# A change to a kernel

A Trainium2 kernel in raw Bass. Each change is traced through the code before it is run; then its result is given, and at the end why.

## The inputs

From the reference program:

~~~python
kernel_name = 'mk_xattn_ffn_d2_seqx_r4_0da4d4'
~~~

The reference program's inputs, by name, type and shape:

~~~text
x: float32 [16, 112, 256]
ctx_1024: float32 [16, 375, 256]
L0_xattn_Wqkv: float32 [256, 768]
L0_xattn_bqkv: float32 [768]
L0_xattn_Wqkv_aux: float32 [256, 768]
L0_xattn_bqkv_aux: float32 [768]
L0_xattn_Wo: float32 [256, 256]
L0_xattn_bo: float32 [256]
L0_xattn_g: float32 [16]
L0_ffn_W1: float32 [8, 256, 512]
L0_ffn_b1: float32 [8, 512]
L0_ffn_W2: float32 [8, 512, 256]
L0_ffn_b2: float32 [8, 256]
L0_ffn_Wr: float32 [256, 8]
L0_ffn_br: float32 [8]
L1_xattn_Wk: float32 [256, 256]
L1_xattn_Wv: float32 [256, 256]
L1_xattn_bv: float32 [256]
L1_xattn_Wq: float32 [256, 256]
L1_xattn_bq: float32 [256]
L1_xattn_Wo: float32 [256, 256]
L1_xattn_bo: float32 [256]
L1_ffn_Wg: float32 [256, 16]
L1_ffn_w1: float32 [16, 256, 1024]
L1_ffn_w2: float32 [16, 1024, 256]
~~~

## The kernel

This version passes the check below. Parts that the changes do not touch are left out, as marked.

~~~python
from contextlib import ExitStack
import concourse.bass as bass
from concourse import mybir
F32 = mybir.dt.float32
BF16 = mybir.dt.bfloat16
I32 = mybir.dt.int32
ALU = mybir.AluOpType
ACT = mybir.ActivationFunctionType
AX = mybir.AxisListType.X
B, T, D = 16, 112, 256
S = 375
H, DH = 16, 16
KC, NC = 125, 3
CHUNKS = ((0, 128), (128, 128), (256, S - 256))
KV = S + T
EPS = 1e-5
TERMS_Q = (0, 0, 1, 0, 2, 1)
TERMS_K = (0, 1, 0, 2, 0, 1)
NT = len(TERMS_Q)
QK = NT * DH
ROWS = QK + 6
HG = 4
P = 128
E0, F0 = 8, 512
# ... lines 25 to 29 left out
REGION = N + P
ROW0 = D + 1
ROW1 = 2 * D + 2
FIRST = 6
assert (B - 1 - FIRST) // 2 * 2 == E0
class Item:
    def __init__(self, i, c, n, unroll=2):
# ... lines 37 to 42 stand in the diff
        return Item(self.i, self.c + k, self.n, self.unroll)
    def number(self, per=1):
        return per * self.c if isinstance(self.i, int) else self.i * (self.unroll * per) + per * self.c
    def count(self, per=1, plus=0):
        const = per * self.c + plus
        assert const > (0 if self.looped() else -1)
        return const if isinstance(self.i, int) else self.i * (self.unroll * per) + const
    def looped(self):
        return not isinstance(self.i, int)
    def turn(self, per=16, plus=0, of=2):
        const = per * (self.c // of) + plus
        assert const > (0 if self.looped() else -1)
        return const if isinstance(self.i, int) else self.i * (self.unroll // of * per) + const
    def at(self):
        return bass.ds(self.number(), 1)
    def rows(self, size):
        return bass.ds(self.number(size), size)
    def real(self):
        return self.looped() or 0 <= self.c < self.n
def steps(engine, step, n, first, last, end, unroll=2):
# ... lines 63 to 65 left out
    with engine.Fori(0, loops) as i:
        for c in range(unroll):
            step(Item(i, first + c, n, unroll))
    for c in range(first + loops * unroll, end):
# ... lines 70 to 75 stand in the diff
    with ExitStack() as ctx:
        g = Shared()
        g.nc = nc
        def sb(name, shape, dt=F32, where=ctx):
            return where.enter_context(nc.sbuf_tensor(name, shape, dt))
        def sem(name):
            handle = nc.alloc_semaphore(name=name)
            if g.phase_sems is not None:
                g.phase_sems.append(handle)
            return handle
# ... lines 86 to 93 left out
        def dram(name, shape, dt=F32):
            return nc.dram_tensor(name, shape, dt, kind="Internal").ap()
        g.sb, g.sem, g.dram = sb, sem, dram
        g.psum = ctx.enter_context(nc.psum_tensor("psum", [P, 8, 512], F32))
        g.bank = [g.psum[:, k, :] for k in range(8)]
        g.xs = sb("xs", [T, B, D])
        g.ident = sb("ident", [P, P])
# ... lines 101 to 112 left out
        g.s_w0 = sem("experts0_loaded")
        g.s_zero = sem("sorted_cleared")
        g.acc = [sb(f"counts{p}", [T, E0], BF16) for p in range(2)]
# ... lines 116 to 122 stand in the diff
            g.ring1 = [sb(f"ring1_{k}", [P, 2, F1], F32, layer1) for k in range(4)]
            g.ring2 = [sb(f"ring2_{k}", [P, F1 // P, D], F32, layer1) for k in range(4)]
            g.s_ring1 = [sem(f"w1_loaded{k}") for k in range(4)]
            g.s_ring2 = [sem(f"w2_loaded{k}") for k in range(4)]
            phase(attention1, nc, a, out, g)
            phase(ffn1, nc, a, out, g)
def attention0(nc, a, g_):
    sem, dram, psum, bank, xs, ident, ident16 = g_.sem, g_.dram, g_.psum, g_.bank, g_.xs, g_.ident, g_.ident16
    neg_half, eps = g_.neg_half, g_.eps
    with ExitStack() as phase:
        def sb(name, shape, dt=F32):
            return g_.sb(name, shape, dt, phase)
# ... lines 135 to 141 stand in the diff
        c_wide = sb("c_wide", [T, D])
# ... lines 143 to 145 left out
        ln_rstd = sb("ln_rstd", [T, 2])
# ... lines 147 to 156 stand in the diff
        max_parts = sb("max_parts", [T, 2, 3, H], BF16)
        mt = sb("mt", [QK, T], BF16)
# ... lines 159 to 164 left out
        sides = normed[0:ROWS, :, :, :].rearrange("t g s d -> t (g s d)").bitcast(BF16)[:, 0:KV]
# ... lines 166 to 174 stand in the diff
            high_done rest_done mid_done low_done scored max_done msplit mt_mm mt_ready
            logits_mm exp_done pv_done pv_out turned_mm inverted scaled mixed_made mixed_mm mixed_ready wo_mm x1_ready
# ... lines 177 to 185 stand in the diff
        def _(sp):
            def load_context(n):
                rows = a["ctx_1024"][n.at()]
                whole = rows[:, 0:2 * P, :].rearrange("o (c k) d -> k (o c) d", k=P)
                sp.dma_start(ctx_in[n.parity][:, 0:2, :], whole).then_inc(s_ctx[n.parity], 16)
                sp.dma_start(ctx_in[n.parity][0:CHUNKS[2][1], 2, :], rows[:, 2 * P:S, :].rearrange("o k d -> k (o d)")).then_inc(s_ctx[n.parity], 16)
            sp.dma_start(xs[:, 0, :], a["x"][0]).then_inc(s["x0_loaded"], 16)
# ... lines 193 to 204 stand in the diff
            sp.dma_start(g_wide[:, :], g_row.broadcast_to((P, H))).then_inc(s["out_loaded"], 16)
            def load_output():
                bo = a["L0_xattn_bo"].rearrange("(o n) -> o n", o=1)
                sp.dma_start(wo[:, :, :], a["L0_xattn_Wo"].rearrange("(a p) n -> p a n", p=P)).then_inc(s["out_loaded"], 16)
                sp.dma_start(c_wide[:, :], bo.broadcast_to((T, D))).then_inc(s["out_loaded"], 16)
                sp.dma_start(r.w[:, :, :], a["L0_ffn_Wr"].rearrange("(k p) e -> p k e", p=P)).then_inc(r.own["loaded"], 16)
                sp.dma_start(r.bias[:, :], a["L0_ffn_br"].rearrange("(o e) -> o e", o=1).broadcast_to((T, E0))).then_inc(r.own["loaded"], 16)
                for o, name in enumerate(("L0_xattn_bqkv", "L0_xattn_bqkv_aux")):
                    row = a[name][2 * D:3 * D].rearrange("(o n) -> o n", o=1)
                    sp.dma_start(bv[o], row.broadcast_to((T, D))).then_inc(s["out_loaded"], 16)
# ... lines 215 to 222 stand in the diff
                empty = g_.empty[:, :].rearrange("p (o n) -> p o n", o=1).broadcast_to((P, 2 * per, ROW0))
                sp.dma_start(places[part], empty).then_inc(g_.s_zero, 16)
            def step(b):
                if not b.looped() and b.c == 0:
                    load_output()
                if (b + 1).real():
                    if not isinstance(b.i, int) or b.c >= 1:
# ... lines 230 to 275 stand in the diff
            def ln(b):
                pool.wait_ge(s["ln_mv_ready"], b.count(1, 1))
                nc.gpsimd.tensor_tensor(ln_rstd[:, 0:1], ln_mv[:, 1:2], eps[0:T, :], ALU.add).then_inc(s["ln_eps_ready"], 1)
# ... lines 279 to 304 left out
            def step(b):
# ... lines 306 to 309 left out
                if (b - 2).real():
                    if not b.looped() and b.c == 2:
# ... lines 312 to 327 stand in the diff
            def mixed_out(n, u):
                act.wait_ge(s["mixed_mm"], n.count(2, u + 1))
                if (n - 1).real():
# ... lines 331 to 338 stand in the diff
                    for k in range(16):
                        keys = T if k % 4 == 0 else CHUNKS[k % 4 - 1][1]
                        act.wait_ge(s["logits_mm"], n.count(16, k + 1))
                        act.wait_ge(s["pv_done"], n.count(16, max(k - 3, 0)))
                        src = bank[4 + k % 2][0:keys, 0:4 * T].rearrange("p (j q) -> p j q", j=4)
# ... lines 344 to 351 left out
                if b.real():
# ... lines 353 to 359 left out
                    for h in range(2):
                        nc.scalar.copy(ct[b.parity][:, h, :], bank[1 + h][:, 0:S]).then_inc(s["ct_ready"], 1)
                if (b - 4).real():
                    r.copy_in(act, b - 4)
                if (b - 2).real():
# ... lines 365 to 371 stand in the diff
                    act.wait_ge(s["v01_mm"], n.count(1, 1))
                    nc.scalar.copy(v[n.parity][:, 0:2, :, 0:DH],
                                   bank[0][:, :].rearrange("p (c h d) -> p c h d", c=2, h=H)).then_inc(s["v_ready"], 1)
                    act.wait_ge(s["v23_mm"], n.count(1, 1))
                    last_rows = CHUNKS[2][1]
                    nc.scalar.copy(v[n.parity][0:last_rows, 2, :, 0:DH],
                                   bank[1][0:last_rows, 0:D].rearrange("p (h d) -> p h d", h=H)).then_inc(s["v_ready"], 1)
                    nc.scalar.copy(v[n.parity][0:T, 3, :, 0:DH],
                                   bank[1][0:T, D:2 * D].rearrange("p (h d) -> p h d", h=H)).then_inc(s["v_ready"], 1)
                if (b - 3).real():
# ... lines 382 to 397 stand in the diff
                        act.wait_ge(s["g_limit"], 1)
                        for o, sign in enumerate((1.0, -1.0)):
# ... lines 400 to 410 stand in the diff
                if not b.looped() and b.c <= 2:
                    dve.wait_ge(s[f"x{b.c}_loaded"], 16)
                row = xs[:, b.at(), :].rearrange("t o d -> t (o d)")
# ... lines 414 to 419 left out
                    dve.wait_ge(s["xt_mm"], (b - 2).count(1, 1))
# ... lines 421 to 426 stand in the diff
                dve.wait_ge(s["g_exp"], 2)
                nc.vector.tensor_scalar(inv_gate[:, :, :], inv_gate[:, :, :], 1.0, None, ALU.add).then_inc(s["inv_gate_ready"], 1)
# ... lines 429 to 431 left out
                for o in range(2):
                    row = bv[o].rearrange("t (h d) -> t h d", h=H)
                    wide = gate[0:T, o, :].rearrange("t (h o) -> t h o", o=1).broadcast_to((T, H, DH))
# ... lines 435 to 441 left out
            def normalise(n, u):
# ... lines 443 to 449 left out
                nc.vector.tensor_tensor(normed[:, :, :, :].rearrange("t g s (j d) -> t (g s j) d", d=DH), turned[:, :, 0:DH],
                                        inv_sum[u][:, :].rearrange("t (k o) -> t k o", o=1).broadcast_to((T, H, DH)), ALU.mult).then_inc(s["scaled"], 1)
                dve.wait_ge(s["scaled"], n.count(2, u + 1))
# ... lines 453 to 465 stand in the diff
                    if (b - 2).real():
# ... lines 467 to 514 left out
                if (b - 3).real():
# ... lines 516 to 518 left out
                    row = xs[:, n.at(), :].rearrange("t o d -> t (o d)")
                    nc.vector.tensor_tensor(row, bank[1][0:T, 0:D], row, ALU.add).then_inc(s["x1_ready"], 1)
                if not b.looped() and b.c == 1:
# ... lines 522 to 531 stand in the diff
                    last = nc.tensor.transpose(bank[4][:, h * T:(h + 1) * T], bv_mix[:, h * P:(h + 1) * P], ident[0:T, 0:T])
# ... lines 533 to 537 left out
            def turn(n, u):
                pe.wait_ge(s["pv_out"], n.count(2, u + 1))
                for g in range(2):
                    for o in range(2):
                        k = 2 * g + o
                        last = nc.tensor.transpose(bank[6 + u][0:T, k * P:(k + 1) * P], pv[u][:, g, o, :], ident[:, :])
                last.then_inc(s["turned_mm"], 1)
            def turn_back(n, u):
                pe.wait_ge(s["mixed_made"], n.count(2, u + 1))
# ... lines 547 to 553 stand in the diff
                    if (n + 1).real():
                        pe.wait_ge(s["rest_done"], n.count(6, 12))
# ... lines 556 to 558 left out
                if k >= 2:
# ... lines 560 to 567 stand in the diff
                if k < 2 and (n - 2).real():
                    pe.wait_ge(*(r.logits_read(n - 2) if k == 0 else r.counts_read(n - 2)))
                if k >= 2:
                    pe.wait_ge(s["exp_done"], n.count(16, k - 1))
# ... lines 572 to 579 stand in the diff
                pe.wait_ge(s["exp_done"], n.count(16, k + 1))
                if k in (0, 8) and (n - 1).real():
                    pe.wait_ge(s["mixed_ready"], (n - 1).count(2, k // 8 + 1))
                keys, chunk, o = (T, 3, 0) if c == 0 else (CHUNKS[c - 1][1], c - 1, 1)
                for j in range(4):
                    h = 4 * g + j
                    col = (2 * (g % 2) + o) * T
# ... lines 587 to 589 left out
            def turn_context(b, h):
                for c, (lo, keys) in enumerate(CHUNKS):
                    last = nc.tensor.transpose(bank[1 + h][:, lo:lo + keys], ctx_in[b.parity][0:keys, c, h * P:(h + 1) * P],
                                               ident[0:keys, 0:keys])
# ... lines 594 to 600 stand in the diff
                if (b - 3).real():
# ... lines 602 to 611 stand in the diff
                        logits(b - 3, k)
# ... lines 613 to 673 left out
                if b.real():
                    pe.wait_ge(s["xt_ready"], b.count(1, 1))
                    pe.wait_ge(s["ct_ready"], b.count(2, 2))
# ... lines 677 to 689 stand in the diff
                        pe.wait_ge(s["v_ready"], (b - 1).count(3, 1))
# ... lines 691 to 693 left out
                if (b - 3).real():
# ... lines 695 to 699 left out
                        last = nc.tensor.matmul(bank[1][0:T, 0:D], mixed[:, h, :], wo[:, h, :], start=(h == 0), stop=(h == 1))
# ... lines 701 to 707 stand in the diff
    r = Shared()
    r.number = sb("number", [T, B])
    r.down = sb("down", [T, experts])
    r.before = sb("before", [T, T], BF16)
# ... lines 712 to 738 left out
    def choose(dve, n, bias=None):
# ... lines 740 to 756 left out
    def count(pe, n):
        pe.wait_ge(s["chosen"], n.count(1, 1))
        if (n - 1).real():
            pe.wait_ge(s["placing"], (n - 1).count(PLACING, 2))
        nc.tensor.matmul(counts, r.before[:, :], r.onehot[:, :], start=True, stop=False)
        nc.tensor.matmul(counts, r.ones[:, :], acc[n.parity][:, :], start=False, stop=True).then_inc(s["counted"], 1)
# ... lines 763 to 786 left out
    r.constants, r.choose, r.count, r.place_rows, r.place_done = constants, choose, count, place_rows, place_done
# ... lines 788 to 791 left out
def router0(nc, g, phase, turn_bank, count_bank):
    def sb(name, shape, dt=F32):
        return g.sb(f"r0_{name}", shape, dt, phase)
# ... lines 795 to 798 left out
    r.bias = sb("bias", [T, E0])
# ... lines 800 to 802 left out
    r.rows = [sb(f"rows{p}", [T, ROW0]) for p in range(2)]
# ... lines 804 to 830 left out
    def turn(pe, n, ident):
        pe.wait_ge(s["normed"], n.count(1, 1))
        for h in range(2):
            last = nc.tensor.transpose(turn_bank[:, h * T:(h + 1) * T], r.rows[n.parity][:, h * P:(h + 1) * P], ident[0:T, 0:T])
        last.then_inc(s["turned"], 1)
# ... lines 836 to 847 left out
    r.empty_rows, r.stats, r.rstd, r.norm, r.turn, r.copy_in, r.score = empty_rows, stats, rstd, norm, turn, copy_in, score
    return r
def ffn0(nc, a, g):
    bank = g.bank
    K2 = F0 // P
    with ExitStack() as phase:
        def sb(name, shape, dt=F32):
            return g.sb("f0_" + name, shape, dt, phase)
# ... lines 856 to 860 left out
# ... lines 861 to 866 stand in the diff
# ... lines 867 to 882 left out
# ... lines 883 to 889 stand in the diff
        def lay_out_pool(pool):
            for t, step, n in ((tile_no, 1, TILES), (edges, P, ROW_TILES), (regions, REGION, E0)):
                nc.gpsimd.iota(t[:, :], [[step, n]], base=0, channel_multiplier=0,
                               allow_small_or_imprecise_dtypes=True).then_inc(s["made"], 1)
# ... lines 894 to 902 left out
        def lay_out_pe(pe):
            pe.wait_ge(s["made"], 5)
            nc.tensor.matmul(bank[5][0:1, 0:E0], ones[:, :], g.acc[B % 2][:, :], start=True, stop=True).then_inc(s["summed"], 1)
# ... lines 906 to 930 left out
            pe.wait_ge(s["b1_loaded"], 16)
            nc.tensor.transpose(bank[6][:, 0:E0 * K2], b1_rows[:, :], g.ident[0:E0 * K2, 0:E0 * K2]).then_inc(s["b1_mm"], 1)
            pe.wait_ge(s["step"], TABLE)
# ... lines 934 to 939 stand in the diff
                at = engine.value_load(nexts_i[0:1, e:e + 1], min_val=0, max_val=E0 * REGION - P)
                engine.dma_start(g.sorted0[bass.ds(at, P), :], g.empty[:, :]).then_inc(s["padded"], 16)
        def lay_out_sp(sp):
            for n in ("Wq", "Wk", "Wo", "Wv"):
                loaded = s["qk_loaded"] if n in ("Wq", "Wk") else s["vo_loaded"]
                sp.dma_start(weights[n][:, :, :], a["L1_xattn_" + n].rearrange("(k p) d -> p k d", p=P)).then_inc(loaded, 16)
            pad(sp, range(0, E0 // 2))
            sp.wait_ge(s["padded"], 16 * E0)
# ... lines 948 to 953 stand in the diff
            act.wait_ge(s["biases_loaded"], 16 * 6)
            nc.scalar.copy(bv_wide[:, :, :], bv[:, :].rearrange("p (k o) -> p k o", o=1).broadcast_to((P, 2, T))).then_inc(s["setup_copy"], 1)
            act.wait_ge(s["setup_mm"], 4)
# ... lines 957 to 961 left out
        def lay_out_dve(dve):
            step = s["step"]
            vec = nc.vector
            def wide(t, rows, to):
# ... lines 966 to 971 left out
            vec.tensor_copy(nexts_i[:, :], nexts[:, :]).then_inc(s["nexts_ready"], 1)
# ... lines 973 to 1001 left out
            vec.tensor_copy(b1[:, :, :], bank[6][:, 0:E0 * K2].rearrange("p (e f) -> p e f", e=E0)).then_inc(s["b1_made"], 1)
            dve.wait_ge(s["b1_made"], 1)
            dve.wait_ge(s["setup_mm"], 5)
            vec.tensor_tensor(g.row[:, :], bank[4][0:T, 0:D], g.row[:, :], ALU.add).then_inc(s["row_made"], 1)
            dve.wait_ge(s["row_made"], 1)
        with ExitStack() as tiles:
# ... lines 1008 to 1012 left out
            up = [tb(f"t0_up{p}", [P, F0]) for p in range(2)]
# ... lines 1014 to 1019 left out
            with block:
# ... lines 1021 to 1026 left out
                            sp.sem_inc(s["sp_turns"], 1)
                            sp.wait_ge(s["index_ready"], (j - 2).count(1, 1))
                            sp.sem_inc(s["sp_turns"], 1)
# ... lines 1030 to 1033 left out
                    def step(j):
                        if (j + 2).real():
                            load(j + 2)
# ... lines 1037 to 1060 left out
                def _(act):
# ... lines 1062 to 1068 left out
                    def step(j):
                        if (j + 1).real():
                            copy_in(j + 1)
                        if (j - 1).real():
                            n = j - 1
                            e = act.value_load(owner_i[0:1, n.at()], min_val=0, max_val=E0 - 1)
                            act.wait_ge(s["back"], n.count(1, 1))
                            if (n - 2).real():
                                act.wait_ge(s["down"], (n - 2).count(1, 1))
                            for f in range(K2):
                                bias = b1[:, bass.ds(e, 1), f:f + 1].rearrange("p o f -> p (o f)")
                                nc.scalar.activation(hid[n.parity][:, f, :], bank[4 + n.parity][:, f * P:(f + 1) * P], ACT.Relu,
                                                     bias=bias).then_inc(s["back_copy"], 1)
# ... lines 1082 to 1089 left out
                            nc.vector.tensor_copy(up[j.parity][:, :], bank[j.parity][:, :]).then_inc(s["up_copy"], 1)
# ... lines 1091 to 1103 left out
                def _(pe):
# ... lines 1105 to 1113 left out
                    def step(j):
# ... lines 1115 to 1125 left out
                        if (j - 2).real():
                            n = j - 2
                            e = pe.value_load(owner_i[0:1, n.at()], min_val=0, max_val=E0 - 1)
                            pe.wait_ge(s["back_copy"], n.count(K2, K2))
                            if (n - 2).real():
# ... lines 1131 to 1137 stand in the diff
                            pe.wait_ge(s["up_copy"], n.count(1, 1))
                            if (n - 2).real():
                                pe.wait_ge(s["back_copy"], (n - 2).count(K2, K2))
# ... lines 1141 to 1144 left out
def attention1(nc, a, out, g):
    bank, xs, ident = g.bank, g.xs, g.ident
    with ExitStack() as phase:
        def sb(name, shape, dt=F32):
            return g.sb("a1_" + name, shape, dt, phase)
# ... lines 1150 to 1153 left out
        made = pair("made", [T, D])
# ... lines 1155 to 1160 left out
        ct = pair("ct", [P, 2, S])
# ... lines 1162 to 1171 left out
        rows = pair("rows", [T, ROW1])
# ... lines 1173 to 1176 left out
        with block:
            @block.sync
            def _(sp):
                def load_cin(b):
                    src = a["ctx_1024"][b.at()].rearrange("o (c k) d -> k (o c) d", k=KC)
# ... lines 1182 to 1185 left out
                        sp.sem_inc(s["sp_turns"], 1)
# ... lines 1187 to 1197 left out
                            sp.sem_inc(s["sp_turns"], 1)
# ... lines 1199 to 1203 left out
                            sp.sem_inc(s["sp_turns"], 1)
# ... lines 1205 to 1210 left out
                        sp.sem_inc(s["sp_turns"], 1)
# ... lines 1212 to 1228 left out
                def step(b):
                    if (b + 1).real():
                        ahead(b + 1)
                    if (b - 2).real():
                        rstd_of(pool, b - 2, 3, mv3, rstd3)
                    if (b - 4).real():
                        r.scatter(pool, b - 4, rows, g.sorted1, E1 * C1)
# ... lines 1236 to 1438 left out
        src = a["L1_ffn_w1"][e.at()].rearrange("o (k p) f -> p (o k) f", p=P)
        sp.dma_start(g.ring1[k][:, :, :], src).then_inc(g.s_ring1[k], 16)
    else:
        src = a["L1_ffn_w2"][e.at()].rearrange("o (k p) d -> p (o k) d", p=P)
        sp.dma_start(g.ring2[k][:, :, :], src).then_inc(g.s_ring2[k], 16)
def ffn1(nc, a, out, g):
    bank = g.bank
# ... lines 1446 to 1463 left out
                        sp.sem_inc(s["sp_turns"], 1)
                        sp.wait_ge(s["down_copy"], (e - 4).count(1, 1))
                        sp.sem_inc(s["sp_turns"], 1)
# ... lines 1467 to 1469 left out
                def step(e):
                    if (e + 2).real():
                        sp.wait_ge(s["x_mm"], e.count(1, 1))
                        sp.sem_inc(s["sp_turns"], 1)
                        load(e + 2)
                    if (e + 4).real():
                        sp.wait_ge(s["up"], e.count(2, 2))
                        sp.sem_inc(s["sp_turns"], 1)
                        load_w(nc, sp, a, g, e + 4, 1)
                    if (e - 1).real() and (e + 3).real():
                        sp.wait_ge(s["down"], (e - 1).count(1, 1))
                        sp.sem_inc(s["sp_turns"], 1)
                        load_w(nc, sp, a, g, e + 3, 2)
# ... lines 1483 to 1485 left out
                def step(e):
                    if e.real():
                        pool.wait_ge(s_in[e.parity], e.turn(16, 16))
                        pool.sem_inc(s["pool_turns"], 1)
                        if (e - 4).real():
                            pool.wait_ge(s_out[e.parity], (e - 4).turn(16, 16))
                            pool.sem_inc(s["pool_turns"], 1)
                        nc.gpsimd.tensor_copy(index[e.quarter][:, :], x_in[e.quarter][:, ROW1 - 1:ROW1]).then_inc(s["index_ready"], 1)
                    if (e - 2).real():
                        n = e - 2
                        pool.wait_ge(s["index_ready"], n.count(1, 1))
                        pool.wait_ge(s["down_copy"], n.count(1, 1))
                        pool.sem_inc(s["pool_turns"], 1)
                        pool.indirect_dma_start(out=out_rows, out_offset=bass.IndirectOffsetOnAxis(index[n.quarter][:, 0:1], 0),
                                                in_=y[n.parity][:, :], in_offset=None, bounds_check=N - 1,
                                                oob_is_err=False).then_inc(s_out[n.parity], 16)
# ... lines 1502 to 1506 left out
                def step(e):
                    if e.real():
                        act.wait_ge(s["x_mm"], e.count(1, 1))
                        if (e - 2).real():
                            act.wait_ge(s["up"], (e - 2).count(2, 2))
                        nc.scalar.copy(xt[e.parity][:, :, :], bank[4 + e.parity][:, 0:2 * C1].rearrange("p (k t) -> p k t", k=2)).then_inc(s["x_copy"], 1)
                    if (e - 1).real():
                        n = e - 1
                        act.wait_ge(s["up"], n.count(2, 1))
                        if (n - 2).real():
                            act.wait_ge(s["down"], (n - 2).count(1, 1))
                        nc.scalar.activation(hid[n.parity][:, 0:KF // 2, :], bank[2 * n.parity][:, 0:4 * C1].rearrange("p (f t) -> p f t", f=KF // 2),
                                             ACT.Relu).then_inc(s["hid_a"], 1)
# ... lines 1520 to 1522 left out
                def step(e):
                    if (e - 2).real():
                        n = e - 2
                        dve.wait_ge(s["down"], n.count(1, 1))
                        if (n - 2).real():
                            dve.wait_ge(s_out[n.parity], (n - 2).turn(16, 16))
                        rows = x_in[n.quarter]
                        nc.vector.scalar_tensor_tensor(out=y[n.parity][:, :], in0=bank[6 + n.parity][0:C1, 0:D], scalar=rows[:, 2 * D:2 * D + 1],
                                                       in1=rows[:, D:2 * D], op0=ALU.mult, op1=ALU.add).then_inc(s["down_copy"], 1)
                    if (e - 1).real():
                        n = e - 1
                        dve.wait_ge(s["up"], n.count(2, 2))
                        if (n - 2).real():
                            dve.wait_ge(s["down"], (n - 2).count(1, 1))
                        nc.vector.tensor_scalar(hid[n.parity][:, KF // 2:KF, :], bank[2 * n.parity + 1][:, 0:4 * C1].rearrange("p (f t) -> p f t", f=KF // 2),
                                                0.0, None, ALU.max).then_inc(s["hid_v"], 1)
# ... lines 1539 to 1589 left out
~~~

## The check

Each version is built for the chip and then run in the instruction-level simulator with its race detector on. The run must end, and the outputs must be finite and agree with the reference within bounds. A version can fail by a data race, a semaphore race, a deadlock, NaN or inf, wrong values, a read of memory that it has not written, or a refusal by the build. The simulator fills memory that was never written with NaN and refuses most reads of bytes that still belong to an earlier tile.

## Change 1, to the kernel above

~~~diff
--- before.py
+++ after.py
@@ -37,6 +37,7 @@
         self.i, self.c, self.n, self.unroll = i, c, n, unroll
         self.parity = c % 2
         self.quarter = c % 4
+        self.third = c % 3
     def __sub__(self, k):
         return Item(self.i, self.c - k, self.n, self.unroll)
     def __add__(self, k):
@@ -70,6 +71,9 @@
         step(Item(0, c, n))
 def attention_steps(engine, step):
     steps(engine, step, B, FIRST, B - 2, B + 5)
+def unrolled_steps(engine, step):
+    for c in range(B + 5):
+        step(Item(0, c, B))
 class Shared:
     pass
 def program(nc, a, out):
@@ -116,7 +120,6 @@
         g.empty = sb("empty", [P, ROW0])
         with ExitStack() as layer0:
             g.w1 = sb("w1", [P, E0, 2, F0], F32, layer0)
-            g.w2 = sb("w2", [P, E0, F0 // P, D], F32, layer0)
             phase(attention0, nc, a, g)
             phase(ffn0, nc, a, g)
         with ExitStack() as layer1:
@@ -135,7 +138,10 @@
         w_x = sb("w_x", [P, 2, 3 * D])
         w_aux = sb("w_aux", [P, 2, 2 * D])
         wo = sb("wo", [P, 2, D])
-        bias_t = sb("bias_t", [P, 6])
+        w_p = sb("w_p", [P, 2, 3, 2, P])
+        bias_rows = sb("bias_rows", [3, D])
+        bias_turned = sb("bias_turned", [3, 2, P])
+        bias_t = sb("bias_t", [P, 2, 3])
         g_wide = sb("g_wide", [P, H])
         inv_gate = sb("inv_gate", [P, 2, H])
         gate = sb("gate", [P, 2, H])
@@ -147,10 +153,12 @@
         xn = [sb(f"xn{p}", [T, D]) for p in range(2)]
         xt = [sb(f"xt{p}", [P, 2, T]) for p in range(2)]
         ct = [sb(f"ct{p}", [P, 2, S]) for p in range(2)]
-        parts = [sb(f"parts{p}", [P, 3, 2, KV + T], BF16) for p in range(2)]
-        rest = sb("rest", [P, 2, KV + T])
-        k_stack = [sb(f"k_stack{p}", [ROWS, H, KV], BF16) for p in range(2)]
-        q_stack = [sb(f"q_stack{p}", [ROWS, H, T], BF16) for p in range(2)]
+        k_parts = [sb(f"k_parts{p}", [P, 3, 2, KV], BF16) for p in range(2)]
+        q_parts = [sb(f"q_parts{p}", [P, 3, 2, T], BF16) for p in range(2)]
+        k_rest = sb("k_rest", [P, 2, KV])
+        q_rest = sb("q_rest", [P, 2, T])
+        k_stack = [sb(f"k_stack{p}", [ROWS, H, KV], BF16) for p in range(3)]
+        q_stack = [sb(f"q_stack{p}", [ROWS, H, T], BF16) for p in range(3)]
         v = [sb(f"v{p}", [P, NC + 1, H, 2 * DH]) for p in range(2)]
         neg_max = sb("neg_max", [T, 2, H])
         max_rest = sb("max_rest", [T, 2, H])
@@ -166,9 +174,7 @@
         bv = [probs[o][0:T, :, :].rearrange("t j q -> t (j q)")[:, 0:D] for o in range(2)]
         bv_mix, bv_t = mixed_rows[:, :, :].rearrange("t u d -> t (u d)"), mixed
         r = router0(nc, g_, phase, bank[4], bank[5])
-        parts_dram = [dram(f"parts_dram{p}", (6, P, KV + T), BF16) for p in range(2)]
-        max_dram = [dram(f"max_dram{p}", (QK, T), BF16) for p in range(2)]
-        s = {n: sem(n) for n in """consts w_loaded x0_loaded x1_loaded x2_loaded bias_loaded out_loaded sides_made sides_ready
+        s = {n: sem(n) for n in """consts w_loaded w_made bias_made bias_mm bias_ready x0_loaded x1_loaded x2_loaded bias_loaded out_loaded sides_made sides_ready
             g_limit g_exp gate_step inv_gate_ready bv_mix bv_mm bv_t c_mm c_ready
             ln_stats_ready ln_mv_ready ln_eps_ready ln_rstd_ready xn_ready xc_ready
             xt_mm ct_mm xt_ready ct_ready v01_mm v23_mm v_ready qk_mm ka0_mm ka1_mm
@@ -177,9 +183,7 @@
             dve_turns pool_turns sp_turns""".split()}
         s_spill = [sem(f"ct_spilled{p}") for p in range(2)]
         s_ctx = [sem(f"ctx_loaded{p}") for p in range(2)]
-        s_parts = [sem(f"parts_written{p}") for p in range(2)]
-        s_stack = [sem(f"stack_ready{p}") for p in range(2)]
-        s_mw = [sem(f"max_written{p}") for p in range(2)]
+        s_stack = [sem(f"stack_ready{p}") for p in range(3)]
         s_mr = [sem(f"max_ready{p}") for p in range(2)]
         block = phase.enter_context(nc.Block())
         @block.sync
@@ -193,12 +197,8 @@
             load_context(Item(0, 0, B))
             sp.dma_start(w_x[:, :, :], a["L0_xattn_Wqkv"].rearrange("(a p) n -> p a n", p=P)).then_inc(s["w_loaded"], 16)
             sp.dma_start(w_aux[:, :, :], a["L0_xattn_Wqkv_aux"][:, D:3 * D].rearrange("(a p) n -> p a n", p=P)).then_inc(s["w_loaded"], 16)
-            for k in range(4):
-                src = a["L0_xattn_bqkv"][k * P:(k + 1) * P].rearrange("(p o) -> p o", o=1)
-                sp.dma_start(bias_t[:, k:k + 1], src).then_inc(s["bias_loaded"], 16)
-            for k in range(2):
-                src = a["L0_xattn_bqkv_aux"][D + k * P:D + (k + 1) * P].rearrange("(p o) -> p o", o=1)
-                sp.dma_start(bias_t[:, 4 + k:5 + k], src).then_inc(s["bias_loaded"], 16)
+            sp.dma_start(bias_rows[0:2, :], a["L0_xattn_bqkv"][0:2 * D].rearrange("(r n) -> r n", r=2)).then_inc(s["bias_loaded"], 16)
+            sp.dma_start(bias_rows[2:3, :], a["L0_xattn_bqkv_aux"][D:2 * D].rearrange("(r n) -> r n", r=1)).then_inc(s["bias_loaded"], 16)
             sp.dma_start(xs[:, 1, :], a["x"][1]).then_inc(s["x1_loaded"], 16)
             sp.dma_start(xs[:, 2:B, :], a["x"][2:B].rearrange("b t d -> t b d")).then_inc(s["x2_loaded"], 16)
             g_row = a["L0_xattn_g"].rearrange("(o h) -> o h", o=1)
@@ -215,8 +215,6 @@
             def load_expert(e):
                 to_1 = g_.w1[:, e.at(), :, :].rearrange("p o k f -> p (o k) f")
                 sp.dma_start(to_1, a["L0_ffn_W1"][e.at()].rearrange("o (k p) f -> p (o k) f", p=P)).then_inc(g_.s_w0, 16)
-                to_2 = g_.w2[:, e.at(), :, :].rearrange("p o k d -> p (o k) d")
-                sp.dma_start(to_2, a["L0_ffn_W2"][e.at()].rearrange("o (k p) d -> p (o k) d", p=P)).then_inc(g_.s_w0, 16)
             def clear_places(part, parts):
                 per = E1 * C1 // P // parts
                 places = g_.sorted1.rearrange("(q p k) (h n) -> q p (k h) n", q=parts, p=P, h=2)
@@ -230,46 +228,38 @@
                         sp.wait_ge(s["ct_mm"], b.count())
                         sp.sem_inc(s["sp_turns"], 1)
                     load_context(b + 1)
-                if (b - 1).real():
-                    n = b - 1
-                    sp.wait_ge(s_parts[n.parity], n.turn(16, 16))
-                    sp.sem_inc(s["sp_turns"], 1)
-                    if (b - 3).real():
-                        sp.wait_ge(s["pv_done"], (b - 3).count(16, 16))
-                    src = parts_dram[n.parity].rearrange("(t a) p n -> t (a p) n", a=2)
-                    for t in range(NT):
-                        rows = slice(DH * t, DH * t + DH)
-                        k_src = src[TERMS_K[t]][:, 0:KV].rearrange("(h d) n -> d h n", d=DH)
-                        q_src = src[TERMS_Q[t]][:, KV:KV + T].rearrange("(h d) n -> d h n", d=DH)
-                        sp.dma_start(k_stack[n.parity][rows, :, :], k_src).then_inc(s_stack[n.parity], 16)
-                        sp.dma_start(q_stack[n.parity][rows, :, :], q_src).then_inc(s_stack[n.parity], 16)
+                if not b.looped() and b.c == 1:
+                    sp.wait_ge(s["sides_made"], 3)
+                    for p in range(3):
+                        wide = sides[QK:ROWS, :].rearrange("k (o n) -> k o n", o=1).broadcast_to((ROWS - QK, H, KV))
+                        sp.dma_start(k_stack[p][QK:ROWS, :, :], wide).then_inc(s["sides_ready"], 16)
                 if (b - 2).real():
                     n = b - 2
                     sp.wait_ge(s["mt_ready"], n.count(1, 1))
-                    sp.dma_start(max_dram[n.parity], mt[:, :]).then_inc(s_mw[n.parity], 16)
-                    sp.wait_ge(s_mw[n.parity], n.turn(16, 16))
-                    sp.dma_start(q_stack[n.parity][QK:ROWS, :, :],
-                                 max_dram[n.parity].rearrange("(k h) n -> k h n", h=H)).then_inc(s_mr[n.parity], 16)
+                    sp.dma_start(q_stack[n.third][QK:ROWS, :, :], mt[:, :]).then_inc(s_mr[n.parity], 16)
                 if b.real():
                     sp.wait_ge(s["ct_ready"], b.count(2, 2))
                     spill = g_.ct_dram[b.at()].rearrange("o p a n -> p (o a) n")
                     sp.sem_inc(s["sp_turns"], 1)
                     sp.dma_start(spill, ct[b.parity][:, :, :]).then_inc(s_spill[b.parity], 16)
                     sp.wait_ge(s["low_done"], b.count(2, 2))
-                    sp.dma_start(parts_dram[b.parity].rearrange("g p n -> p g n"),
-                                 parts[b.parity][:, :, :, :].rearrange("p t a n -> p (t a) n")).then_inc(s_parts[b.parity], 16)
-                if b.looped():
+                    if (b - 3).real():
+                        sp.wait_ge(s["logits_mm"], (b - 3).count(16, 16))
+                    for t in range(NT):
+                        rows = slice(DH * t, DH * t + DH)
+                        sp.dma_start(k_stack[b.third][rows, :, :], k_parts[b.parity][:, TERMS_K[t], :, :]).then_inc(s_stack[b.third], 16)
+                        sp.dma_start(q_stack[b.third][rows, :, :], q_parts[b.parity][:, TERMS_Q[t], :, :]).then_inc(s_stack[b.third], 16)
+                if FIRST <= b.c < FIRST + E0:
                     load_expert(b - FIRST)
-                    return
                 if b.c == 1:
                     sp.wait_ge(r.own["emptied"], 2)
                     sp.dma_start(g_.sorted0[E0 * REGION:E0 * REGION + P, :], g_.empty[:, :]).then_inc(g_.s_zero, 16)
                 if b.c in (4, 5):
                     clear_places(b.c - 4, 2)
-            attention_steps(sp, step)
+            unrolled_steps(sp, step)
             for p in range(2):
                 sp.wait_ge(s_spill[p], 16 * B // 2)
-            sp.wait_ge(g_.s_w0, 16 * E0 * 2)
+            sp.wait_ge(g_.s_w0, 16 * E0)
             sp.wait_ge(g_.s_zero, 16 * 3)
         @block.gpsimd
         def _(pool):
@@ -312,16 +302,16 @@
                         pool.wait_ge(s["c_ready"], 1)
                     add_c(b - 2)
                 if b.real():
-                    for k, (lo, hi, need) in enumerate(((S, KV + T, 5), (0, S, 6))):
+                    for k, (rest, parts, need) in enumerate(((q_rest, q_parts, 5), (k_rest, k_parts, 6))):
                         pool.wait_ge(s["rest_done"], b.count(6, need))
                         pool.sem_inc(s["pool_turns"], 1)
-                        nc.gpsimd.tensor_copy(parts[b.parity][:, 1, :, lo:hi], rest[:, :, lo:hi]).then_inc(s["mid_done"], 1)
+                        nc.gpsimd.tensor_copy(parts[b.parity][:, 1, :, :], rest[:, :, :]).then_inc(s["mid_done"], 1)
                         pool.wait_ge(s["mid_done"], b.count(2, k + 1))
-                        nc.gpsimd.tensor_tensor(parts[b.parity][:, 2, :, lo:hi], rest[:, :, lo:hi],
-                                                parts[b.parity][:, 1, :, lo:hi], ALU.subtract).then_inc(s["low_done"], 1)
+                        nc.gpsimd.tensor_tensor(parts[b.parity][:, 2, :, :], rest[:, :, :],
+                                                parts[b.parity][:, 1, :, :], ALU.subtract).then_inc(s["low_done"], 1)
                 if (b - 4).real():
                     r.scatter(pool, b - 4, r.rows, g_.sorted0, E0 * REGION)
-            attention_steps(pool, step)
+            unrolled_steps(pool, step)
             r.scattered_all(pool)
         @block.scalar
         def _(act):
@@ -331,8 +321,8 @@
                     act.wait_ge(s["wo_mm"], (n - 1).count(1, 1))
                 nc.scalar.copy(mixed[:, u, :], bank[6 + u][:, 0:T]).then_inc(s["mixed_ready"], 1)
             def high_k(b, h):
-                nc.scalar.activation(parts[b.parity][:, 0, h, 0:S], bank[(0, 3)[h]][:, 0:S], ACT.Identity,
-                                     bias=bias_t[:, 4 + h:5 + h]).then_inc(s["high_done"], 1)
+                nc.scalar.activation(k_parts[b.parity][:, 0, h, 0:S], bank[(0, 3)[h]][:, 0:S], ACT.Identity,
+                                     bias=bias_t[:, h, 2:3]).then_inc(s["high_done"], 1)
             def step(b):
                 if (b - 3).real():
                     n = b - 3
@@ -365,7 +355,7 @@
                     n = b - 2
                     act.wait_ge(s["mt_mm"], n.count(1, 1))
                     if (b - 3).real():
-                        act.wait_ge(s_mw[(b - 3).parity], (b - 3).turn(16, 16))
+                        act.wait_ge(s_mr[(b - 3).parity], (b - 3).turn(16, 16))
                     nc.scalar.copy(mt[:, :], bank[3][0:QK, 256:256 + T // 2].bitcast(BF16)).then_inc(s["mt_ready"], 1)
                 if (b - 1).real():
                     n = b - 1
@@ -382,16 +372,16 @@
                     mixed_out(b - 3, 1)
                 if b.real():
                     if (b - 2).real():
-                        act.wait_ge(s_parts[b.parity], (b - 2).turn(16, 16))
+                        act.wait_ge(s_stack[(b - 2).third], (b - 2).turn(192, 192, 3))
                     if not b.looped() and b.c == 0:
-                        act.wait_ge(s["bias_loaded"], 16 * 6)
+                        act.wait_ge(s["bias_ready"], 1)
                     act.wait_ge(s["ka1_mm"], b.count(1, 1))
                     high_k(b, 1)
                     act.wait_ge(s["qk_mm"], b.count(1, 1))
                     for h in range(2):
-                        for o, col in enumerate((S, KV)):
-                            nc.scalar.activation(parts[b.parity][:, 0, h, col:col + T], bank[2][:, (2 * h + o) * T:(2 * h + o + 1) * T],
-                                                 ACT.Identity, bias=bias_t[:, (2, 0)[o] + h:(2, 0)[o] + h + 1]).then_inc(s["high_done"], 1)
+                        for o, high in enumerate((k_parts[b.parity][:, 0, h, S:KV], q_parts[b.parity][:, 0, h, :])):
+                            nc.scalar.activation(high, bank[2][:, (2 * h + o) * T:(2 * h + o + 1) * T],
+                                                 ACT.Identity, bias=bias_t[:, h, 1 - o:2 - o]).then_inc(s["high_done"], 1)
                     act.wait_ge(s["ka0_mm"], b.count(1, 1))
                     high_k(b, 0)
                     if not b.looped() and b.c == 1:
@@ -400,11 +390,7 @@
                             nc.scalar.activation(inv_gate[:, o, :], g_wide[:, :], ACT.Exp, scale=sign).then_inc(s["g_exp"], 1)
                         act.wait_ge(s["bv_mm"], 1)
                         nc.scalar.copy(bv_t[:, :, :], bank[4][:, 0:2 * T].rearrange("p (a t) -> p a t", a=2)).then_inc(s["bv_t"], 1)
-                        act.wait_ge(s["sides_made"], 3)
-                        for p in range(2):
-                            wide = sides[QK:ROWS, :].rearrange("k (o n) -> k o n", o=1).broadcast_to((ROWS - QK, H, KV))
-                            nc.scalar.copy(k_stack[p][QK:ROWS, :, :], wide).then_inc(s["sides_ready"], 1)
-            attention_steps(act, step)
+            unrolled_steps(act, step)
         @block.vector
         def _(dve):
             def ln(b):
@@ -421,6 +407,18 @@
                 nc.vector.tensor_scalar(xn[b.parity][:, :], row, ln_mv[:, 0:1], ln_rstd[:, 1:2],
                                         ALU.subtract, ALU.mult).then_inc(s["xn_ready"], 1)
             ln(Item(0, 0, B))
+            def heads_inside():
+                dve.wait_ge(s["bias_loaded"], 32)
+                nc.vector.tensor_copy(bias_turned[:, :, :].rearrange("r a (d h) -> r a d h", d=DH),
+                                      bias_rows[:, :].rearrange("r (h a d) -> r a d h", a=2, d=DH)).then_inc(s["bias_made"], 1)
+                dve.wait_ge(s["w_loaded"], 32)
+                for c in range(2):
+                    for o, raw in enumerate((w_x[:, c, 0:D], w_x[:, c, D:2 * D], w_aux[:, c, 0:D])):
+                        nc.vector.tensor_copy(w_p[:, c, o, :, :].rearrange("p a (d h) -> p a d h", d=DH),
+                                              raw.rearrange("p (h a d) -> p a d h", a=2, d=DH)).then_inc(s["w_made"], 1)
+                dve.wait_ge(s["bias_mm"], 1)
+                nc.vector.tensor_copy(bias_t[:, :, :], bank[7][:, 0:6].rearrange("p (a o) -> p a o", a=2)).then_inc(s["bias_ready"], 1)
+            heads_inside()
             def gates():
                 dve.wait_ge(s["out_loaded"], 16 * 5)
                 nc.vector.tensor_scalar(g_wide[:, :], g_wide[:, :], -80.0, 80.0, ALU.max, ALU.min).then_inc(s["g_limit"], 1)
@@ -453,13 +451,13 @@
                 nc.vector.tensor_tensor(mixed_rows[:, u, :].rearrange("t (g d) -> t g d", g=2), normed[:, :, 0, :], normed[:, :, 1, :],
                                         ALU.add).then_inc(s["mixed_made"], 1)
             def rest_k(b, h):
-                nc.vector.scalar_tensor_tensor(out=rest[:, h, 0:S], in0=bank[(0, 3)[h]][:, 0:S], scalar=bias_t[:, 4 + h:5 + h],
-                                               in1=parts[b.parity][:, 0, h, 0:S], op0=ALU.add, op1=ALU.subtract).then_inc(s["rest_done"], 1)
+                nc.vector.scalar_tensor_tensor(out=k_rest[:, h, 0:S], in0=bank[(0, 3)[h]][:, 0:S], scalar=bias_t[:, h, 2:3],
+                                               in1=k_parts[b.parity][:, 0, h, 0:S], op0=ALU.add, op1=ALU.subtract).then_inc(s["rest_done"], 1)
             def rest_qk(b):
                 for h in range(2):
-                    for o, col in enumerate((S, KV)):
-                        nc.vector.scalar_tensor_tensor(out=rest[:, h, col:col + T], in0=bank[2][:, (2 * h + o) * T:(2 * h + o + 1) * T],
-                                                       scalar=bias_t[:, (2, 0)[o] + h:(2, 0)[o] + h + 1], in1=parts[b.parity][:, 0, h, col:col + T],
+                    for o, (rest, high) in enumerate(((k_rest[:, h, S:KV], k_parts[b.parity][:, 0, h, S:KV]), (q_rest[:, h, :], q_parts[b.parity][:, 0, h, :]))):
+                        nc.vector.scalar_tensor_tensor(out=rest, in0=bank[2][:, (2 * h + o) * T:(2 * h + o + 1) * T],
+                                                       scalar=bias_t[:, h, 1 - o:2 - o], in1=high,
                                                        op0=ALU.add, op1=ALU.subtract).then_inc(s["rest_done"], 1)
             def step(b):
                 for k in range(8):
@@ -522,10 +520,14 @@
                     gates()
                     dve.wait_ge(s["c_mm"], 1)
                     nc.vector.tensor_tensor(c_wide[:, :], bank[5][0:T, 0:D], c_wide[:, :], ALU.add).then_inc(s["c_ready"], 1)
-            attention_steps(dve, step)
+            unrolled_steps(dve, step)
         @block.tensor
         def _(pe):
             pe.wait_ge(s["consts"], 6)
+            pe.wait_ge(s["bias_made"], 1)
+            for h in range(2):
+                last = nc.tensor.transpose(bank[7][:, 3 * h:3 * h + 3], bias_turned[:, h, :], ident[0:3, 0:3])
+            last.then_inc(s["bias_mm"], 1)
             def constant_row():
                 pe.wait_ge(s["bv_mix"], 1)
                 for h in range(2):
@@ -547,7 +549,7 @@
                 nc.tensor.transpose(bank[6 + u][:, 0:T], mixed_rows[:, u, :], ident[0:T, 0:T]).then_inc(s["mixed_mm"], 1)
             def max_scores(n, k):
                 if k == 0:
-                    pe.wait_ge(s_stack[n.parity], n.turn(192, 192))
+                    pe.wait_ge(s_stack[n.third], n.turn(192, 192, 3))
                     if (n + 1).real():
                         pe.wait_ge(s["rest_done"], n.count(6, 11))
                 if k == 1:
@@ -560,8 +562,8 @@
                     pe.wait_ge(s["max_done"], n.count(8, k - 1))
                 for j in range(2):
                     h = 2 * k + j
-                    last = nc.tensor.matmul(bank[2 - 2 * (k % 2) + j][0:T, 0:KV], q_stack[n.parity][0:QK, h, :],
-                                            k_stack[n.parity][0:QK, h, :], start=True, stop=True)
+                    last = nc.tensor.matmul(bank[2 - 2 * (k % 2) + j][0:T, 0:KV], q_stack[n.third][0:QK, h, :],
+                                            k_stack[n.third][0:QK, h, :], start=True, stop=True)
                 last.then_inc(s["scored"], 1)
             def logits(n, k):
                 g, c = k // 4, k % 4
@@ -572,8 +574,8 @@
                 lo, keys = (S, T) if c == 0 else CHUNKS[c - 1]
                 for j in range(4):
                     h = 4 * g + j
-                    last = nc.tensor.matmul(bank[4 + k % 2][0:keys, j * T:(j + 1) * T], k_stack[n.parity][:, h, lo:lo + keys],
-                                            q_stack[n.parity][:, h, :], start=True, stop=True)
+                    last = nc.tensor.matmul(bank[4 + k % 2][0:keys, j * T:(j + 1) * T], k_stack[n.third][:, h, lo:lo + keys],
+                                            q_stack[n.third][:, h, :], start=True, stop=True)
                 last.then_inc(s["logits_mm"], 1)
             def values(n, k):
                 g, c = k // 4, k % 4
@@ -594,7 +596,7 @@
                 return last
             def keys_of(b, h):
                 for a_ in range(2):
-                    last = nc.tensor.matmul(bank[(0, 3)[h]][:, 0:S], w_aux[:, a_, h * P:(h + 1) * P], ct[b.parity][:, a_, :],
+                    last = nc.tensor.matmul(bank[(0, 3)[h]][:, 0:S], w_p[:, a_, 2, h, :], ct[b.parity][:, a_, :],
                                             start=(a_ == 0), stop=(a_ == 1))
                 last.then_inc(s[f"ka{h}_mm"], 1)
             def step(b):
@@ -602,10 +604,8 @@
                     n = b - 3
                     if not b.looped() and b.c == 3:
                         pe.wait_ge(s["c_ready"], 1)
-                        pe.wait_ge(s["sides_ready"], 1)
+                        pe.wait_ge(s["sides_ready"], 48)
                         pe.wait_ge(s["inv_gate_ready"], 9)
-                    if not b.looped() and b.c == 4:
-                        pe.wait_ge(s["sides_ready"], 2)
                     pe.wait_ge(s_mr[n.parity], n.turn(16, 16))
                 for k in range(16):
                     if (b - 3).real():
@@ -677,13 +677,13 @@
                     if (b - 2).real():
                         pe.wait_ge(s["mt_ready"], (b - 2).count(1, 1))
                     if not b.looped() and b.c == 0:
-                        pe.wait_ge(s["w_loaded"], 32)
+                        pe.wait_ge(s["w_made"], 6)
+                        pe.wait_ge(s["bias_ready"], 1)
                     keys_of(b, 1)
                     for h in range(2):
                         for o in range(2):
-                            col = (1 - o) * D + h * P
                             for a_ in range(2):
-                                last = nc.tensor.matmul(bank[2][:, (2 * h + o) * T:(2 * h + o + 1) * T], w_x[:, a_, col:col + P],
+                                last = nc.tensor.matmul(bank[2][:, (2 * h + o) * T:(2 * h + o + 1) * T], w_p[:, a_, 1 - o, h, :],
                                                         xt[b.parity][:, a_, :], start=(a_ == 0), stop=(a_ == 1))
                     last.then_inc(s["qk_mm"], 1)
                     if (b - 1).real():
@@ -701,7 +701,7 @@
                     last.then_inc(s["wo_mm"], 1)
                 if not b.looped() and b.c == 1:
                     constant_row()
-            attention_steps(pe, step)
+            unrolled_steps(pe, step)
 def batch_routing(nc, g, phase, experts, region, tag, scores, scored, counts, acc):
     def sb(name, shape, dt=F32):
         return g.sb(f"{tag}_{name}", shape, dt, phase)
@@ -861,6 +861,7 @@
         TABLE = 15
         SETUP = 5
         b2 = sb("b2", [P, E0, D])
+        w2 = sb("w2", [P, E0, K2, D])
         b1_rows = sb("b1_rows", [E0 * K2, P])
         b1 = sb("b1", [P, E0, K2])
         ones = sb("ones", [T, 1], BF16)
@@ -883,7 +884,7 @@
         offset = sb("offset", [1, TILES])
         owner_i = sb("owner_i", [1, TILES], I32)
         offset_i = sb("offset_i", [1, TILES], I32)
-        s = {n: g.sem("f0_" + n) for n in """qk_loaded vo_loaded biases_loaded b1_loaded b1_mm b1_made setup_mm setup_copy row_made loaded made summed step nexts_ready padded x_mm x_copy up up_copy back back_copy down down_copy
+        s = {n: g.sem("f0_" + n) for n in """w2_loaded qk_loaded vo_loaded biases_loaded b1_loaded b1_mm b1_made setup_mm setup_copy row_made loaded made summed step nexts_ready padded x_mm x_copy up up_copy back back_copy down down_copy
             index_ready sp_turns pool_turns""".split()}
         s_in = [g.sem(f"f0_tile_loaded{p}") for p in range(2)]
         s_out = [g.sem(f"f0_tile_stored{p}") for p in range(2)]
@@ -934,6 +935,7 @@
             pe.wait_ge(s["b1_made"], 1)
             pe.wait_ge(s["setup_copy"], SETUP)
             pe.wait_ge(s["row_made"], 1)
+            pe.wait_ge(s["w2_loaded"], 16 * E0)
         def pad(engine, experts):
             engine.wait_ge(s["nexts_ready"], 1)
             for e in experts:
@@ -948,6 +950,8 @@
             sp.wait_ge(s["step"], TABLE)
         def lay_out_act(act):
             pad(act, range(E0 // 2, E0))
+            for e in range(E0):
+                act.dma_start(w2[:, e, :, :], a["L0_ffn_W2"][e].rearrange("(k p) d -> p k d", p=P)).then_inc(s["w2_loaded"], 16)
             act.wait_ge(s["setup_mm"], 2)
             nc.scalar.copy(wo_t[:, :, :], bank[0][:, :].rearrange("p (k d) -> p k d", k=2)).then_inc(s["setup_copy"], 1)
             nc.scalar.copy(g.w_qk[:, :, :], bank[1][:, :].rearrange("p (k d) -> p k d", k=2)).then_inc(s["setup_copy"], 1)
@@ -1131,7 +1135,7 @@
                                 pe.wait_ge(s["down_copy"], (n - 2).count(1, 1))
                             for f in range(K2):
                                 last = nc.tensor.matmul(bank[6 + n.parity][:, 0:D], hid[n.parity][:, f, :],
-                                                        g.w2[:, bass.ds(e, 1), f, :].rearrange("p o d -> p (o d)"), start=(f == 0), stop=(f == K2 - 1))
+                                                        w2[:, bass.ds(e, 1), f, :].rearrange("p o d -> p (o d)"), start=(f == 0), stop=(f == K2 - 1))
                             last.then_inc(s["down"], 1)
                         if (j - 1).real():
                             n = j - 1
~~~

### Trace

1. Hunks in order.
- `Item.third`, and `unrolled_steps` with 21 static steps.
- `g.w2` leaves layer0.
- Adds `w_p`, `bias_rows`, `bias_turned`; `bias_t` becomes [P,2,3].
- `parts`/`rest` split into `k_`/`q_` versions; `k_stack`/`q_stack` grow to three slots.
- DRAM bounces and `s_parts`, `s_mw` go; `s_stack` has three semaphores.
- SP: two bias loads, SBUF-to-SBUF stack loads, sides by DMA, `mt` sent directly, w1 only.
- Pool, ACT and DVE take the new names; DVE gains `heads_inside`; PE transposes the bias into bank 7 and uses `w_p`.
- ffn0 has its own `w2`, loaded from ACT.

2. Space. Attention0 gains one `k_stack` (16·487·2 = 15584 B), one `q_stack` (3584), `w_p` (2·3·2·128·4 = 6144) and about 2 KiB of bias rows: some 27.4 KB. It loses `g.w2`, 8·4·256·4 = 32768 B. In ffn0 the same 32768 B returns. Neither phase grows.

3. Do the permuted columns reach the right heads? Raw column = 32h + 16a + d with h in 0..7, so head 2h+a. `w_p` places it in half a at column 8d+h, hence partition 8d+h of `k_parts[:, t, a, :]`. The DMA source [128,2,487] runs as d, h, a, n, and 16d + 2h + a is the order of destination [16,16,487] (d, head, n). For partition 9, a=1: d=1, h=1, head 3, flat block 19 = 16+3. The orders match.

4. Are such DMAs legal? The two shapes differ, with equal counts (128·2·487 = 16·16·487). Both sides keep partitions in dim 0, which is what the Trainium skill's DMA rules require of an SBUF side. It also gives the engine split as the largest k ≤ 16 dividing both slowest dims, here 16 for 128 and 16, so the dims need not be equal for the hardware. `mt[:, :]` [96,112] into [6,16,112] also keeps order (k h); k = 6. Whether the builder insists on equal shapes is not shown, and no printed line refuses them.

5. Bias. `bias_rows` rows: 0 = q, 1 = k, 2 = auxiliary k. Transposes put them at bank 7 columns 3h+r, and the copy reads `(a o)`, giving `bias_t[:, h, r]`. ACT uses `1 - o`: o=0 gives k, o=1 gives q; the matmul uses `w_p[:, a_, 1 - o, h, :]` in the same columns. Index 2 serves `keys_of` and `high_k`. The permuting copies into `bias_turned` and `w_p` have three free dims, fp32 SBUF. The [3,128] transpose uses a 3×3 identity, after `consts` 6.

6. Startup cycle? DVE runs `ln(0)`, then `bias_loaded` 32 (two loads), `w_loaded` 32, six copies, `bias_mm`. PE waits `consts`, `bias_made`, transposes, signals `bias_mm`. SP issues those loads without waiting. ACT waits `bias_ready` at step 0. Nothing points back. PE lost its `w_loaded` wait, but `w_made` 6 follows DVE's `w_loaded` 32, covering the raw V columns. DVE's later reads of `bias_t` follow ACT's `high_done`, itself after `bias_ready`.

7. Bank 7. Could PE overwrite it while DVE reads columns 0:6? PE waits `bias_ready` before `keys_of(0, 1)`. Earlier in step 0, printed `turn_context` writes banks 1 and 2. The bank of the x transposes is left out; nothing printed puts it in 7.

8. Slot reuse in the stacks. Item 0 uses slot 0, item 3 slot 0 again; SP step 3 waits `logits_mm` 16 first. `max_scores(0)` precedes those logits, and PE matmuls complete in program order. Item 15 (slot 0) waits logits of 12, count 208. The maxima rows for item 3 are written at SP step 5, still later. `pv_done` is no longer needed, since values read V and probabilities, not these stacks.

9. `s_stack` counts. Twelve DMAs times 16 = 192 per item. Item 3: 192·1 + 192 = 384, and PE and ACT both ask 384. The next increments on a semaphore need `logits_mm` (PE's wait passed) and `low_done(n+3)`, which needs ACT's high parts after its step n+2 wait. Every wait is for a full total, so no partial count can satisfy it.

10. Reuse of `k_parts`/`q_parts`. ACT at step b waits all 192 of item b-2. Pool writes parts 1 and 2 only after `rest_done(b)`, downstream of `high_done(b)`. Pool takes q at need 5 and k at 6; the order is k half 1, four qk, k half 0, so whole-k at 6 is right. The DVE guard on reusing the rests is left out. Its first writer, `rest_k`, needed Pool's second `low_done` before as well; that also follows Pool's q work.

11. `mt`. ACT's wait moved to `s_mr` of b-3, the very DMA that reads `mt`. The next `s_mr` increment of that parity (item b-1) waits `mt_ready(b-1)`, later on ACT, and PE's `mt_mm(b-1)`, after PE's step b wait. Ordered.

12. Sides. SP waits `sides_made` 3 at step 1, then three broadcasts give 48. PE waits 48 before the first logits. `normed` is overwritten by `normalise`, which is behind PV and the turning transposes, so behind those logits. The producer of `sides_made` is left out; SP has already issued the output loads of step 0.

13. Steady deadlock? SP step b waits `mt_ready(b-2)`, `low_done(b)`, `logits_mm(b-3)`. PE step b needs `s_mr(b-3)` from SP step b-1 and `s_stack(b-2)` from SP step b-2. Context b+1 is loaded at the start of SP step b. All edges go to earlier work. At steps 16 to 18 the drains send only maxima.

14. Unrolling. All five engines switch, and every item is static as in the old prologue. `load_expert` runs at c = 6..13, items 0..7: `s_w0` = 128 = 16·8. `b.c == 1`, 4 and 5 occur once; `s_zero` stays 48.

15. ffn0 `w2`. ACT issues eight HWDGE loads, total 128; PE waits `w2_loaded` 128 at the end of its layout. Destination [P,4,256] equals the source view. The matmul indexes it as before.

16. Weighing. No fault follows from the printed lines. The riskiest access is the direct load into `k_stack[b.third]`, closed by `sp.wait_ge(s["logits_mm"], (b - 3).count(16, 16))` with matching element order. Remaining doubt: a builder check on DMA shapes and the unseen bank of the x transposes. The forecast is a pass.

Verdict before the run: it passes the check (chance of passing: 77 in 100).

### Result

The version passed the check. It also gave the right result on a Trainium2 chip.

## Why change 1 passed

A near version failed with a data race:

~~~text
PsumBankConflict: PSUM bank conflict (core 0): DVE READ(psum) and the earlier PE WRITE(psum) both use PSUM bank 2, partitions 0-31, and nothing orders them: the earlier instruction is PE instruction #5 and engine DVE is only synchronized with PE instructions through #2.
Prior Instruction I-3924 :  PE Matmult out=[dt.float32@psum_set+1280:[[4096, 128], [1, 119]]] in=[dt.float32@ident_set:[[128, 119], [1, 119]], dt.float32@ctx_in0_set+640:[[768, 119], [1, 128]]] start_tensor_calc=True stop_tensor_calc=True is_transpose=True tile_size=(128, 128) tile_position=(0, 0) 
[cut]
~~~

From that version to this one:

~~~diff
--- before.py
+++ after.py
@@ -418,5 +418,5 @@
                                               raw.rearrange("p (h a d) -> p a d h", a=2, d=DH)).then_inc(s["w_made"], 1)
                 dve.wait_ge(s["bias_mm"], 1)
-                nc.vector.tensor_copy(bias_t[:, :, :], bank[2][:, 0:6].rearrange("p (a o) -> p a o", a=2)).then_inc(s["bias_ready"], 1)
+                nc.vector.tensor_copy(bias_t[:, :, :], bank[7][:, 0:6].rearrange("p (a o) -> p a o", a=2)).then_inc(s["bias_ready"], 1)
             heads_inside()
             def gates():
@@ -527,5 +527,5 @@
             pe.wait_ge(s["bias_made"], 1)
             for h in range(2):
-                last = nc.tensor.transpose(bank[2][:, 3 * h:3 * h + 3], bias_turned[:, h, :], ident[0:3, 0:3])
+                last = nc.tensor.transpose(bank[7][:, 3 * h:3 * h + 3], bias_turned[:, h, :], ident[0:3, 0:3])
             last.then_inc(s["bias_mm"], 1)
             def constant_row():
~~~

The most fragile place is the startup turn of the bias. PE transposes `bias_turned` into PSUM, signals `bias_mm`, and DVE copies columns 0:6 into `bias_t`. PE does not stop there: its next printed wait on DVE's copy is `pe.wait_ge(s["bias_ready"], 1)`, just before `keys_of(b, 1)`. Until then `turn_context` may write `bank[1 + h]`, that is banks 1 and 2.

The near version put the bias in `bank[2]`. Its message names a PE transpose at psum+1280 from `ctx_in0` +640. In elements, 1280 = 2·512 + 256 is bank 2, column 256, and 640 = 2·256 + 128 is chunk 2, h = 1, with 119 keys. DVE was synchronized with PE only through #2, which are likely the two bias transposes. Columns 0:6 and 256:375 are disjoint, but the message rejects the shared bank and partitions. The Trainium skill's PSUM page gives the same rule, by bank and quadrant rather than address.

Here `nc.tensor.transpose(bank[7][:, 3 * h:3 * h + 3], ...)` and the matching copy use a bank that printed `turn_context` does not touch. Printed `keys_of` and the qk matmuls come after `bias_ready`. The other rerouted data rests on full-count waits, such as `logits_mm` before a `k_stack` slot is refilled. The chip run gave the right result.

The trace in hindsight. Step 7 decided it: it asked whether PE could overwrite the bias bank during the copy and found `turn_context` on banks 1 and 2, the near version's collision.

Step 13 is false in one phrase: "At steps 16 to 18 the drains send only maxima". `(b - 2).real()` holds at steps 16 and 17, for items 14 and 15; at step 18 item 16 is not real, so no maxima are sent. The conclusion stands.

Step 7 left the x transposes' bank open, and step 10 leaned on an unseen DVE guard for the rests. Step 12 had no printed producer of `sides_made`, and step 13 took the place of `max_scores` from left-out lines. The pass settles that this build accepts the unequal DMA shapes of step 4 and that no bank 7 conflict was detected.

To carry over. When a startup step borrows a PSUM bank, list every PSUM access, read or write, the producing engine can issue between its signal and its wait for the reader's copy, and compare whole banks and partition quadrants, not columns.
